# Startup of the attention phase: weight loading, on-chip bf16 casts and a deeper input ring

A Trainium2 kernel in raw Bass for eight cores, reviewed for correctness before it was run.

## The reference

~~~python
import numpy as np
import jax
import jax.numpy as jnp
def _softmax(x, axis=-1):
    return jax.nn.softmax(x, axis=axis)
def _gelu(x):
    return jax.nn.gelu(x, approximate=True)
def _silu(x):
    return jax.nn.silu(x)
def _sigmoid(x):
    return jax.nn.sigmoid(x)
def _layernorm(x, axis=-1, eps=1e-5):
    m = jnp.mean(x, axis=axis, keepdims=True)
    v = jnp.var(x, axis=axis, keepdims=True)
    return (x - m) / jnp.sqrt(v + eps)
def _scatter_add(tgt, idx, src, axis=0):
    return tgt.at[idx].add(src)
def _segment_sum(src, seg, n):
    return jax.ops.segment_sum(src, seg, n)
kernel_name = 'mk_prb_d1_jaxref_1024_09bb2d'
def setup_inputs(seed: int = 0):
    np.random.seed(seed)
    _w = jnp.asarray
    def _L0_attn_setup():
        import jax, jax.numpy as jnp
        from jax import lax
        import numpy as np
        import math
        EMBED_DIM = 1024
        NUM_HEADS = 16
        REDUCTION = 2
        key = jax.random.key(seed)
        ks = jax.random.split(key, 11)
        B, N, C = (2, 4096, EMBED_DIM)
        s = 1.0 / math.sqrt(C)
        return {'x': jax.random.normal(ks[0], (B, N, C), jnp.float32), 'q_w': jax.random.normal(ks[1], (C, C), jnp.float32) * s, 'q_b': jax.random.normal(ks[2], (C,), jnp.float32) * s, 'k_w': jax.random.normal(ks[3], (C, C), jnp.float32) * s, 'k_b': jax.random.normal(ks[4], (C,), jnp.float32) * s, 'v_w': jax.random.normal(ks[5], (C, C), jnp.float32) * s, 'v_b': jax.random.normal(ks[6], (C,), jnp.float32) * s, 'conv_w': jax.random.normal(ks[7], (C, 1, 3), jnp.float32) * 0.5, 'conv_b': jax.random.normal(ks[8], (C,), jnp.float32) * 0.1, 'out_w': jax.random.normal(ks[9], (C, C), jnp.float32) * s, 'out_b': jax.random.normal(ks[10], (C,), jnp.float32) * s}
    _L0_attn_in = _L0_attn_setup()
    def _L0_ffn_setup():
        import jax, jax.numpy as jnp
        import numpy as np
        H = 1024
        I = 4096
        E = 4
        LN_EPS = 1e-12
        def _layer_norm(x, gamma, beta, eps=LN_EPS):
            mu = jnp.mean(x, axis=-1, keepdims=True)
            var = jnp.mean(jnp.square(x - mu), axis=-1, keepdims=True)
            return (x - mu) * jax.lax.rsqrt(var + eps) * gamma + beta
        key = jax.random.key(seed)
        ks = jax.random.split(key, 8)
        B, S = (4, 512)
        scale = 0.02
        return {'hidden_states': jax.random.normal(ks[0], (B, S, H), jnp.float32), 'W_router': jax.random.normal(ks[1], (H, E), jnp.float32) * scale, 'W1': jax.random.normal(ks[2], (E, H, I), jnp.float32) * scale, 'b1': jax.random.normal(ks[3], (E, I), jnp.float32) * scale, 'Wo': jax.random.normal(ks[4], (I, H), jnp.float32) * scale, 'bo': jax.random.normal(ks[5], (H,), jnp.float32) * scale, 'ln_gamma': jnp.ones((H,), jnp.float32), 'ln_beta': jnp.zeros((H,), jnp.float32)}
    _L0_ffn_in = _L0_ffn_setup()
    _d = {
        "L0_attn_x": _L0_attn_in["x"],
        "L0_attn_q_w": _L0_attn_in["q_w"],
        "L0_attn_q_b": _L0_attn_in["q_b"],
        "L0_attn_k_w": _L0_attn_in["k_w"],
        "L0_attn_k_b": _L0_attn_in["k_b"],
        "L0_attn_v_w": _L0_attn_in["v_w"],
        "L0_attn_v_b": _L0_attn_in["v_b"],
        "L0_attn_conv_w": _L0_attn_in["conv_w"],
        "L0_attn_conv_b": _L0_attn_in["conv_b"],
        "L0_attn_out_w": _L0_attn_in["out_w"],
        "L0_attn_out_b": _L0_attn_in["out_b"],
        "L0_ffn_W_router": _L0_ffn_in["W_router"],
        "L0_ffn_W1": _L0_ffn_in["W1"],
        "L0_ffn_b1": _L0_ffn_in["b1"],
        "L0_ffn_Wo": _L0_ffn_in["Wo"],
        "L0_ffn_bo": _L0_ffn_in["bo"],
        "L0_ffn_ln_gamma": _L0_ffn_in["ln_gamma"],
        "L0_ffn_ln_beta": _L0_ffn_in["ln_beta"],
    }
    _x0 = _d["L0_attn_x"]
    _d["L0_attn_x"] = jax.random.normal(jax.random.fold_in(jax.random.key(seed), 1), (16, 2048, 1024), dtype=_x0.dtype)
    del _x0
    return _d
def reference(L0_attn_x, L0_attn_q_w, L0_attn_q_b, L0_attn_k_w, L0_attn_k_b, L0_attn_v_w, L0_attn_v_b, L0_attn_conv_w, L0_attn_conv_b, L0_attn_out_w, L0_attn_out_b, L0_ffn_W_router, L0_ffn_W1, L0_ffn_b1, L0_ffn_Wo, L0_ffn_bo, L0_ffn_ln_gamma, L0_ffn_ln_beta):
    def _L0_attn_ref(x, q_w, q_b, k_w, k_b, v_w, v_b, conv_w, conv_b, out_w, out_b):
        import jax, jax.numpy as jnp
        from jax import lax
        import numpy as np
        import math
        EMBED_DIM = 1024
        NUM_HEADS = 16
        REDUCTION = 2
        B, N, C = x.shape
        H = NUM_HEADS
        D = C // H
        scale = 1.0 / math.sqrt(D)
        q = x @ q_w.T + q_b
        xd = jnp.transpose(x, (0, 2, 1))
        xd = lax.conv_general_dilated(xd, conv_w, window_strides=(REDUCTION,), padding=[(1, 1)], feature_group_count=C, dimension_numbers=('NCH', 'OIH', 'NCH'))
        xd = xd + conv_b[None, :, None]
        xd = jnp.transpose(xd, (0, 2, 1))
        k = xd @ k_w.T + k_b
        v = xd @ v_w.T + v_b
        Nk = k.shape[1]
        q = q.reshape(B, N, H, D).transpose(0, 2, 1, 3)
        k = k.reshape(B, Nk, H, D).transpose(0, 2, 1, 3)
        v = v.reshape(B, Nk, H, D).transpose(0, 2, 1, 3)
        att = jnp.einsum('bhnd,bhmd->bhnm', q, k) * scale
        att = jax.nn.softmax(att, axis=-1)
        out = jnp.einsum('bhnm,bhmd->bhnd', att, v)
        out = out.transpose(0, 2, 1, 3).reshape(B, N, C)
        return out @ out_w.T + out_b
    def _L0_ffn_ref(hidden_states, W_router, W1, b1, Wo, bo, ln_gamma, ln_beta):
        import jax, jax.numpy as jnp
        import numpy as np
        H = 1024
        I = 4096
        E = 4
        LN_EPS = 1e-12
        def _layer_norm(x, gamma, beta, eps=LN_EPS):
            mu = jnp.mean(x, axis=-1, keepdims=True)
            var = jnp.mean(jnp.square(x - mu), axis=-1, keepdims=True)
            return (x - mu) * jax.lax.rsqrt(var + eps) * gamma + beta
        B, S, _ = hidden_states.shape
        x = hidden_states.reshape(-1, H)
        logits = x @ W_router
        expert_idx = jnp.argmax(logits, axis=-1)
        h = jnp.einsum('th,ehi->tei', x, W1) + b1
        h = jax.nn.gelu(h, approximate=False)
        onehot = jax.nn.one_hot(expert_idx, E, dtype=x.dtype)
        intermediate = jnp.einsum('te,tei->ti', onehot, h)
        y = intermediate @ Wo + bo + x
        y = _layer_norm(y, ln_gamma, ln_beta)
        return y.reshape(B, S, H)
    x = L0_attn_x
    xn = _layernorm(x, axis=-1)
    x = x + _L0_attn_ref(xn, L0_attn_q_w, L0_attn_q_b, L0_attn_k_w, L0_attn_k_b, L0_attn_v_w, L0_attn_v_b, L0_attn_conv_w, L0_attn_conv_b, L0_attn_out_w, L0_attn_out_b) + _L0_ffn_ref(xn, L0_ffn_W_router, L0_ffn_W1, L0_ffn_b1, L0_ffn_Wo, L0_ffn_bo, L0_ffn_ln_gamma, L0_ffn_ln_beta)
    return x
~~~

## The kernel before

This version passed the check below.

Parts that the change does not touch are left out, as marked.

~~~python
import numpy as np
import contextlib
import concourse.bass as bass
import concourse.mybir as mybir
from concourse.bass_utils import run_bass_kernel_spmd
F32 = mybir.dt.float32
BF16 = mybir.dt.bfloat16
I32 = mybir.dt.int32
U8 = mybir.dt.uint8
AF = mybir.ActivationFunctionType
ALU = mybir.AluOpType
AX = mybir.AxisListType
N_CORES = 8
D = 1024
CC = 8
NE = 4
NIS = 8
NH = 16
HP = NH // 2
LN1_EPS = 1e-5
LN2_EPS = 1e-12
ENGS = ("sync", "scalar", "vector", "tensor", "gpsimd")
# ... lines 23 to 27 left out
class Emitter:
    def __init__(self):
        self.ops = {e: [] for e in ENGS}
    def emit(self, eng, fn, waits=(), incs=()):
        ws = tuple((s, v) for (s, v) in waits if v and v > 0)
        for s, k in incs:
            s.n += k
        self.ops[eng].append((fn, ws, tuple(incs)))
    def run(self, eng_name, eng):
        for fn, waits, incs in self.ops[eng_name]:
            for s, v in waits:
                eng.wait_ge(s.h, v)
            instr = fn(eng) if fn is not None else None
            for s, k in incs:
                instr.then_inc(s.h, k)
def pack_inputs(inputs):
    f = np.ascontiguousarray
    d = {}
    def packT(w):
        return f(w.T.reshape(CC, 128, D).transpose(1, 0, 2).reshape(128, CC * D))
    d["qwT"] = packT(np.asarray(inputs["L0_attn_q_w"], np.float32))
    d["kwT"] = packT(np.asarray(inputs["L0_attn_k_w"], np.float32))
    d["vwT"] = packT(np.asarray(inputs["L0_attn_v_w"], np.float32))
    d["owT"] = packT(np.asarray(inputs["L0_attn_out_w"], np.float32))
    d["qb"] = f(np.asarray(inputs["L0_attn_q_b"], np.float32).reshape(CC, 128).T)
    d["kb"] = f(np.asarray(inputs["L0_attn_k_b"], np.float32).reshape(CC, 128).T)
    cw = np.asarray(inputs["L0_attn_conv_w"], np.float32).reshape(D, 3)
    d["convw"] = f(cw.reshape(CC, 128, 3).transpose(1, 0, 2).reshape(128, CC * 3))
    d["convb"] = f(np.asarray(inputs["L0_attn_conv_b"], np.float32).reshape(CC, 128).T)
    wr = np.asarray(inputs["L0_ffn_W_router"], np.float32)
    d["wr"] = f(wr.T)
    w1 = np.asarray(inputs["L0_ffn_W1"], np.float32)
    d["w1"] = f(w1.reshape(NE, CC, 128, NIS, 512).transpose(0, 3, 2, 1, 4)
                .reshape(NE * NIS, 128, 4, 1024).transpose(0, 2, 1, 3))
    b1 = np.asarray(inputs["L0_ffn_b1"], np.float32)
    d["b1"] = f(b1.reshape(NE, 32, 128).transpose(0, 2, 1).reshape(NE * 128, 32))
    wo = np.asarray(inputs["L0_ffn_Wo"], np.float32)
    d["wo"] = f(wo.reshape(NIS, 4, 128, D))
    d["rows"] = f(np.stack([
        np.asarray(inputs["L0_ffn_ln_gamma"], np.float32),
# ... lines 68 to 73 left out
    d["tri"] = f(np.triu(np.ones((128, 128), np.float32), 1))
    return d
class Tok:
    def __init__(self):
# ... lines 78 to 81 left out
def build_nc(seq=2048, nb=2, debug=False):
    NT = seq // 128
    KEYS = seq // 2
    NKC = KEYS // 128
    NQB = seq // 512
    NTOK = nb * seq
    TILE = 256
    NF = NTOK // TILE
    NHF = NE - 1
    NJ = NF + NHF
    NSL = 2 * NF + NHF
    UNITS = []
    for u in range(NF):
        UNITS.append(u)
        if u % (NF // NHF) == NF // NHF - 1 and u < NF - 1 and len(UNITS) - u - 1 < NHF - 1:
            UNITS.append(NF + len(UNITS) - u - 1)
    UNITS.append(NJ - 1)
    NW1SLOT = 6
    NPAIR = NQB * HP
    nc = bass.Bass("TRN2", target_bir_lowering=False)
    def din(name, shape, dt=F32):
        return nc.dram_tensor(name, shape, dt, kind="ExternalInput").ap()
    def dint(name, shape, dt):
        return nc.dram_tensor(name, shape, dt, kind="Internal").ap()
    x_d = din("x", [NTOK, D])
    out_d = nc.dram_tensor("out", [NTOK, D], F32, kind="ExternalOutput").ap()
    qwT_d, kwT_d, vwT_d, owT_d = [din(n, [128, CC * D]) for n in ("qwT", "kwT", "vwT", "owT")]
    qb_d, kb_d = din("qb", [128, CC]), din("kb", [128, CC])
    convw_d, convb_d = din("convw", [128, CC * 3]), din("convb", [128, CC])
    wr_d = din("wr", [NE, D])
    w1_d = din("w1", [NE * NIS, 4, 128, 1024])
    b1_d = din("b1", [NE * 128, 32])
    wo_d = din("wo", [NIS, 4, 128, 1024])
    rows_d = din("rows", [5, D])
    tri_d, eye_d = din("tri", [128, 128]), din("eye", [128, 128])
    scrWo = dint("scrWo", [NIS * 128, 4 * D], BF16)
    scrW1 = dint("scrW1", [NE * NIS * 128, CC * 512], BF16)
    xn_d = dint("xn_d", [NTOK + 128, D], F32)
    xa_d = dint("xa_d", [NTOK + 128, D], F32)
    st = contextlib.ExitStack()
    def sb(name, shape, dt):
        return st.enter_context(nc.sbuf_tensor(name, shape, dt))
    def mksem(name):
        return Sem(st.enter_context(nc.semaphore(name)), name)
    sCONST, sCAST, sROW, sRT, sRT2 = [mksem(n) for n in ("sCONST", "sCAST", "sROW", "sRT", "sRT2")]
    sWQ, sWK, sWV, sWO, sWR, sVB = [mksem(n) for n in ("sWQ", "sWK", "sWV", "sWO", "sWR", "sVB")]
    sX = [mksem(f"sX{i}") for i in range(4)]
    sXN = [mksem(f"sXN{i}") for i in range(4)]
    sSTL = [mksem(f"sSTL{i}") for i in range(3)]
    sSTS = [mksem(f"sSTS{i}") for i in range(3)]
    sW1 = [mksem(f"sW1_{i}") for i in range(6)]
    sWo = [mksem(f"sWo{i}") for i in range(NIS)]
    sB1 = [mksem(f"sB1_{i}") for i in range(2)]
    sXG = [mksem(f"sXG{i}") for i in range(3)]
    sXA = [mksem(f"sXA{i}") for i in range(2)]
    sYO = [mksem(f"sYO{i}") for i in range(2)]
    sT, sSC, sV, sG = mksem("sT"), mksem("sSC"), mksem("sV"), mksem("sG")
    own = {"tensor": sT, "scalar": sSC, "vector": sV, "gpsimd": sG}
    E = Emitter()
    K = Tok()
    def op(eng, fn, waits=(), inc=True):
        E.emit(eng, fn, waits=list(waits), incs=[(own[eng], 1)] if inc else [])
        return (own[eng], own[eng].n)
    def dma(eng, fn, sem, waits=()):
        E.emit(eng, fn, waits=list(waits), incs=[(sem, 16)])
        return (sem, sem.n)
    eye_bf = sb("eye_bf", [128, 128], BF16)
    ones64 = sb("ones64", [128, 64], BF16)
    qb_sb = sb("qb_sb", [128, CC], F32)
    kb_sb = sb("kb_sb", [128, CC], F32)
    convw_sb = sb("convw_sb", [128, CC * 3], F32)
    convb_sb = sb("convb_sb", [128, CC], F32)
    texp = sb("texp", [1, NJ], I32)
    perm = sb("perm", [128, NSL], I32)
    masks_all = sb("masks_all", [128, nb * NT * NE], F32)
    lg = sb("lg", [128, NT * NE], F32)
    mtmp = sb("mtmp", [128, NT], F32)
    lst = sb("lst", [128, 4, 12], F32)
    lmv = sb("lmv", [128, 4, 2], F32)
    lrs = sb("lrs", [128, 4, 4], F32)
    mhalf = sb("mhalf", [128, 2], F32)
    b1t = sb("b1t", [128, 2, 32], F32)
    mv = sb("mv", [128, 2, 2], F32)
    bst = sb("bst", [128, 2, 12], F32)
    rsd = sb("rsd", [128, 4], F32)
    def place(name, shape, dt, off):
        with contextlib.ExitStack() as c:
            if off:
                c.enter_context(nc.sbuf_tensor("pad_" + name, [128, off], U8))
            return c.enter_context(nc.sbuf_tensor(name, shape, dt))
    def bank(name, shape, dt, at):
        with contextlib.ExitStack() as c:
            if at:
                c.enter_context(nc.psum_tensor("pad_" + name, [128, at * 512], F32))
            return c.enter_context(nc.psum_tensor(name, shape, dt))
    KB = 1024
    O_QT, O_KT, O_V, O_OW, O_QW, O_VW, O_KW, O_ROWS = [k * KB for k in (0, 32, 48, 64, 80, 96, 112, 128)]
    O_XNT = 144 * KB
    O_XNB = O_XNT + 2 * 8320
    O_P = O_XNB + 4 * KB
    O_OTP = O_P + 8 * KB
    O_RC = O_OTP + 16 * KB
    O_STG = O_RC + 2 * KB
    qT = place("qT", [128, NQB, HP, 512], BF16, O_QT)
    kT = place("kT", [128, HP, KEYS], BF16, O_KT)
    v_sb = place("v_sb", [128, NKC, D], BF16, O_V)
    ow = place("ow", [128, CC * D], BF16, O_OW)
    qw = place("qw", [128, CC * D], BF16, O_QW)
    vw = place("vw", [128, CC * D], BF16, O_VW)
    kw = place("kw", [128, CC * D], BF16, O_KW)
    wrb = place("wrb", [128, NE, D], F32, O_XNT)
    row = [place(f"row{i}", [128, D], F32, O_ROWS + i * 4 * KB) for i in range(4)]
    xnT = [place(f"xnT{i}", [128, CC, 520], BF16, O_XNT + i * 8320) for i in range(2)]
    dump = place("dump", [128, D], F32, O_XNB)
    xnb = [place(f"xnb{i}", [128, D], BF16, O_XNB + i * 2 * KB) for i in range(2)]
    vb_bc = place("vb_bc", [128, D], F32, O_P)
    ctmp = [place(f"ctmp{i}", [128, 256], F32, O_P + 4 * KB + i * KB) for i in range(4)]
    pbuf = [place(f"pbuf{i}", [128, 1024], BF16, O_P + i * 2 * KB) for i in range(4)]
    xd = [place(f"xd{i}", [128, CC, 256], BF16, O_OTP + i * 4 * KB) for i in range(2)]
    otp = [place(f"otp{i}", [128, HP, 512], BF16, O_OTP + i * 8 * KB) for i in range(2)]
    rc = place("rc", [128, 512], F32, O_RC)
    stg = [place(f"stg{i}", [128, D], F32, O_STG + i * 4 * KB) for i in range(3)]
    ps_s = [bank(f"ps_s{i}", [128, 1024], F32, 2 * i) for i in range(2)]
    ps_q = [bank(f"ps_q{i}", [128, 512], F32, i) for i in range(4)]
    ps_a = [bank(f"ps_a{i}", [128, 512], F32, 4 + 2 * i) for i in range(2)]
    ps_m = [bank(f"ps_m{i}", [128, 512], F32, 5 + 2 * i) for i in range(2)]
    ps_t = {i: bank(f"ps_t{i}", [128, CC, 128], BF16, i) for i in (5, 7)}
    m_const = None
    for dst, src in [(eye_bf, eye_d), (qb_sb, qb_d), (kb_sb, kb_d), (convw_sb, convw_d), (convb_sb, convb_d)]:
        m_const = dma("gpsimd", lambda g, d_=dst, s_=src: g.dma_start(d_[:, :], s_[:, :]), sCONST)
    op("vector", lambda v: v.memset(mhalf[:, :], -0.5))
    m_ones = op("vector", lambda v: v.memset(ones64[:, :], 1.0))
    def load_w(dst, src, sem, waits=()):
        return dma("gpsimd", lambda g: g.dma_start(dst[:, :], src[:, :]), sem, waits)
    W = {}
    ring = {"n": 0, "free": [[], [], [], []], "xnb": [[], []]}
    tile_in = {}
    xn_at, xnt_at = {}, {}
    q_last, kv_last, conv_last = {}, {}, {}
    def a_load(gt):
        s_ = ring["n"] % 4
        ring["n"] += 1
        m = dma("sync", lambda s, s_=s_: s.dma_start(row[s_][:, :], x_d[gt * 128:(gt + 1) * 128, :]),
                sX[s_], ring["free"][s_])
        tile_in[gt] = [s_, m]
    def a_stats(gt):
        s_, m = tile_in[gt]
        for h in range(2):
            m2 = op("vector", lambda v, h_=h: v.bn_stats(
                lst[:, s_, 6 * h_:6 * h_ + 6], row[s_][:, h_ * 512:(h_ + 1) * 512]), [m])
        m = op("vector", lambda v: v.bn_aggr(lmv[:, s_, :], lst[:, s_, :]), [m2])
        m = op("vector", lambda v: v.tensor_scalar(
            lrs[:, s_, 0:1], lmv[:, s_, 1:2], LN1_EPS, None, op0=ALU.add), [m])
        m = op("gpsimd", lambda g: g.tensor_tensor(
            lrs[:, s_, 1:2], lrs[:, s_, 0:1], mhalf[:, 0:1], op=ALU.pow), [m])
        m = op("gpsimd", lambda g: g.tensor_scalar(
            lrs[:, s_, 2:3], lmv[:, s_, 0:1], lrs[:, s_, 1:2], -1.0, op0=ALU.mult, op1=ALU.mult), [m])
        tile_in[gt].append(m)
    def a_norm(gt):
        s_, _, m = tile_in[gt]
        x2 = gt % 2
        m2 = op("scalar", lambda s: s.activation(
            xnb[x2][:, :], row[s_][:, :], AF.Identity, bias=lrs[:, s_, 2:3], scale=lrs[:, s_, 1:2]),
            [m] + ring["xnb"][x2] + ([K.router] if gt >= NT else []))
        m1 = op("gpsimd", lambda g: g.tensor_scalar(
            row[s_][:, :], row[s_][:, :], lrs[:, s_, 1:2], lrs[:, s_, 2:3], op0=ALU.mult, op1=ALU.add), [m2])
        xn_at[gt] = dma("sync", lambda s: s.dma_start(xn_d[gt * 128:(gt + 1) * 128, :], row[s_][:, :]),
                        sXN[s_], [m1])
        ring["free"][s_] = [xn_at[gt]]
        tile_in[gt].append(m2)
    def a_transpose(gt, at):
        b, t = divmod(gt, NT)
        blk, q = t // 4, t % 4
        x2, dst = gt % 2, xnT[(t // 4) % 2]
        gb = b * NQB + blk
        m2 = tile_in[gt][3]
        for cc in range(CC):
            m = op("tensor", lambda t_, c=cc: t_.transpose(
                ps_t[at][:, c, :], xnb[x2][:, c * 128:(c + 1) * 128], eye_bf[:, :]),
                ([m2, m_const] + K.bank[at]) if cc == 0 else [], inc=cc == CC - 1)
        ring["xnb"][x2] = [m]
        w = [m]
        if gb >= 2:
            w.append(q_last[gb - 2])
        if b:
# ... lines 267 to 269 left out
        if q == 3:
            xnt_at[gb] = me
    qev, kev, vev = {}, {}, {}
    s_last, pv_last = {}, {}
    qr = [0]
    def acc_bank():
        r = qr[0] % 4
        qr[0] += 1
        return r
    xd_free = [[], []]
    conv_m = {}
    tap = [[], []]
    def conv(b, blk, cc):
        x = xnT[blk % 2]
        i = cc % 2
        gb = b * NQB + blk
        w = [xnt_at[gb], m_const]
        if cc == 0:
            if blk == 0:
                conv_m["edge", gb] = op("vector", lambda v: v.memset(x[:, :, 7:8], 0.0), w)
            else:
                conv_m["edge", gb] = op("vector", lambda v: v.tensor_copy(
                    x[:, :, 7:8], xnT[(blk - 1) % 2][:, :, 519:520]), w)
            w = w + xd_free[blk % 2] + ([pv_last[b - 1]] if b else [])
        w.append(conv_m["edge", gb])
        m = op("scalar", lambda s: s.activation(
            ctmp[2 * i][:, :], x[:, cc, 7:518:2], AF.Identity, bias=convb_sb[:, cc:cc + 1],
            scale=convw_sb[:, 3 * cc:3 * cc + 1]), w + tap[i])
        m = op("vector", lambda v: v.scalar_tensor_tensor(
            ctmp[2 * i + 1][:, :], x[:, cc, 8:519:2], convw_sb[:, 3 * cc + 1:3 * cc + 2], ctmp[2 * i][:, :],
            op0=ALU.mult, op1=ALU.add), [m])
        tap[i] = [m]
        conv_m[gb] = op("vector", lambda v: v.scalar_tensor_tensor(
            xd[blk % 2][:, cc, :], x[:, cc, 9:520:2], convw_sb[:, 3 * cc + 2:3 * cc + 3], ctmp[2 * i + 1][:, :],
            op0=ALU.mult, op1=ALU.add), [m])
    def q_group(b, blk, oc):
        gb = b * NQB + blk
        r = acc_bank()
        for cc in range(CC):
            m = op("tensor", lambda t, c=cc: t.matmul(
                ps_q[r][:, :], qw[:, c * D + oc * 128:c * D + (oc + 1) * 128], xnT[blk % 2][:, c, 8:520],
                start=(c == 0), stop=(c == CC - 1)),
                ([W["q"], xnt_at[gb]] + K.bank[r]) if cc == 0 else [], inc=cc == CC - 1)
        q_last[gb] = m
        w = [m, m_const] + ([s_last[(b - 1, blk)]] if b else [])
        qev[(b, blk)] = op("scalar", lambda s: s.activation(
            qT[:, blk, oc, :], ps_q[r][:, :], AF.Identity, bias=qb_sb[:, oc:oc + 1]), w)
        K.bank[r] = [qev[(b, blk)]]
    def k_group(b, blk, oc):
        gb = b * NQB + blk
        r = acc_bank()
        for cc in range(CC):
            m = op("tensor", lambda t, c=cc: t.matmul(
                ps_q[r][:, 0:256], kw[:, c * D + oc * 128:c * D + (oc + 1) * 128], xd[blk % 2][:, c, :],
                start=(c == 0), stop=(c == CC - 1)),
                ([W["k"], conv_m[gb]] + K.bank[r]) if cc == 0 else [], inc=cc == CC - 1)
        kv_last["k", gb] = m
        w = [m, m_const] + ([s_last[(b - 1, NQB - 1)]] if b else [])
        kev[(b, blk)] = op("scalar", lambda s: s.activation(
            kT[:, oc, blk * 256:(blk + 1) * 256], ps_q[r][:, 0:256], AF.Identity, bias=kb_sb[:, oc:oc + 1]), w)
        K.bank[r] = [kev[(b, blk)]]
    def v_group(b, blk, kt, oh):
        gb = b * NQB + blk
        r = acc_bank()
        for cc in range(CC):
            m = op("tensor", lambda t, c=cc: t.matmul(
                ps_q[r][:, :], xd[blk % 2][:, c, kt * 128:(kt + 1) * 128],
                vw[:, c * D + oh * 512:c * D + (oh + 1) * 512], start=(c == 0), stop=(c == CC - 1)),
                ([W["v"], conv_m[gb]] + K.bank[r]) if cc == 0 else [], inc=cc == CC - 1)
        kv_last["v", gb] = m
        xd_free[blk % 2] = [m]
        w = [m, W["vb"]] + ([pv_last[b - 1]] if b else [])
        vev[(b, blk)] = op("vector", lambda v: v.tensor_tensor(
            v_sb[:, 2 * blk + kt, oh * 512:(oh + 1) * 512], ps_q[r][:, :],
            vb_bc[:, oh * 512:(oh + 1) * 512], op=ALU.add), w)
        K.bank[r] = [vev[(b, blk)]]
    def project(b, order, todo):
        W["vb"] = dma("sync", lambda s: s.dma_start(vb_bc[:, :], rows_d[4:5, :].broadcast_to([128, D])), sVB,
                      [pv_last[b - 1]] if b else [])
        for kind, blk in order:
            for i in range(4 if kind == "v" else 8):
                for fn in todo.get((kind, blk, i), []):
                    fn()
                if kind == "q":
# ... lines 354 to 358 left out
        for e in range(NE):
            W["wr"] = dma("sync", lambda s, e_=e: s.dma_start(
                wrb[:, e_, :], wr_d[e_:e_ + 1, :].broadcast_to([128, D])), sWR,
                [q_last[b * NQB + NQB - 1], conv_m[b * NQB + NQB - 1]])
    def router(b):
        got = {}
        def fetch(t):
            s_ = ring["n"] % 4
            ring["n"] += 1
            gt = b * NT + t
# ... lines 369 to 446 left out
    def attention(b, side):
        NG = NPAIR * NKC
        s_at, e_at, pv_at = {}, {}, {}
        def scores(g):
# ... lines 451 to 457 left out
            for h in range(2):
                m = op("tensor", lambda t, h_=h: t.matmul(
                    ps_s[g % 2][:, h_ * 512:(h_ + 1) * 512],
                    kT[64 * h_:64 * (h_ + 1), hp, kc * 128:(kc + 1) * 128],
                    qT[64 * h_:64 * (h_ + 1), qb, hp, :], start=True, stop=True), w if h == 0 else [], inc=h == 1)
            s_at[g] = m
            s_last[(b, qb)] = m
        def expo(g):
            w = [s_at[g]]
            if g >= 4:
                w.append(pv_at[g - 4])
            elif g == 0:
                w = w + [vev[(b, NQB - 1)], conv_m[b * NQB + NQB - 1]]
            e_at[g] = op("scalar", lambda s: s.activation(
                pbuf[g % 4][:, :], ps_s[g % 2][:, :], AF.Exp, scale=0.125), w)
        def values(g):
# ... lines 474 to 481 left out
            for h in range(2):
                op("tensor", lambda t, h_=h: t.matmul(
                    ps_a[si][64 * h_:64 * (h_ + 1), :], v_sb[:, kc, (2 * hp + h_) * 64:(2 * hp + h_ + 1) * 64],
                    pbuf[g % 4][:, h_ * 512:(h_ + 1) * 512], start=(kc == 0), stop=(kc == NKC - 1)),
                    w if h == 0 else [], inc=False)
            for h in range(2):
                m = op("tensor", lambda t, h_=h: t.matmul(
                    ps_m[si][64 * h_:64 * (h_ + 1), :], ones64[:, :],
                    pbuf[g % 4][:, h_ * 512:(h_ + 1) * 512], start=(kc == 0), stop=(kc == NKC - 1)),
                    inc=h == 1)
            pv_at[g] = m
            pv_last[b] = m
            if kc == NKC - 1:
                m = op("vector", lambda v: v.reciprocal(rc[:, :], ps_m[si][:, :]), [m] + K.rc)
                K.bank[5 + 2 * si] = [m]
                w = [m]
                if qb >= 2:
                    w.append(op_last[(b, qb - 2)])
                elif b:
                    w = w + [op_last[(b - 1, NQB - 2 + qb)], kv_last["v", b * NQB + NQB - 1]]
                else:
                    w.append(kv_last["v", b * NQB + NQB - 1])
                m = op("vector", lambda v: v.tensor_tensor(
                    otp[qb % 2][:, hp, :], ps_a[si][:, :], rc[:, :], op=ALU.mult), w)
                K.bank[4 + 2 * si] = [m]
                otp_at[(b, qb)] = m
                K.rc = [m]
        scores(0)
        scores(1)
        for g in range(NG):
            P, kc = divmod(g, NKC)
            qb, hp = divmod(P, HP)
            if kc == 0 and 2 <= P <= 26 + b or kc == 4 and b and P in (3, 6, 10, 14, 18, 22, 25):
                cast_piece()
            if kc == 0 and P == 4:
                for t in range(3):
                    load_out_x(b * NT + t)
            expo(g)
            if g + 2 < NG:
                scores(g + 2)
            if kc == 5 and qb >= 1:
                out_unit(b, qb - 1, hp, (P + 1) % 2)
            if kc == 1:
                flush_stores()
            side(P, kc)
            values(g)
        for i in range(4):
            K.bank[i] = [e_at[NG - 1]]
    def out_tail(b):
        def unit(u):
            out_unit(b, NQB - 1, u, u % 2)
            flush_stores()
        return [lambda u_=u: unit(u_) for u in range(2 * 4)]
    def route():
        NTT = nb * NT
        NM = NTT * NE
        at = [O_KW]
        def rsb(name, shape, dt=F32):
            t = place("rt_" + name, shape, dt, at[0])
            at[0] += (shape[1] * 4 + 31) // 32 * 32
            return t
        tri = rsb("tri", [128, 128])
        onesf = rsb("ones", [128, 128])
# ... lines 545 to 556 left out
        jf = rsb("jf", [1, 3 * NJ])
        zero = place("rt_zero", [128, D], F32, O_KW + 12 * KB)
        ohl = place("rt_ohl", [128, NTT, 128], BF16, O_ROWS)
        ohr = place("rt_ohr", [128, NTT, 3, NSL], BF16, O_ROWS + 8 * KB)
        def dve(fn, waits=()):
            return op("vector", fn, list(waits) + [(sV, sV.n)])
        m0 = kv_last["k", nb * NQB - 1]
        m_tri = dma("sync", lambda s: s.dma_start(tri[:, :], tri_d[:, :]), sRT, [m0, (sV, sV.n)])
# ... lines 565 to 596 left out
        SH = TILE.bit_length() - 1
        yield "cum"
        def c(k, e=None):
            return cnt[:, k * NE:(k + 1) * NE] if e is None else cnt[:, k * NE + e:k * NE + e + 1]
        NFULL, SPARE, FBASE = [cnt[:, 10 * NE + i:10 * NE + i + 1] for i in range(3)]
        HALVES, FULL, ODD, FPRE, OPRE, OBASE, FSLOT, FROWS, SHIFT = range(1, 10)
# ... lines 603 to 665 left out
        H = NTT // 2
# ... lines 667 to 706 left out
    M = {}
# ... lines 708 to 732 left out
    def by_expert(s, table, base, rows, step):
# ... lines 734 to 738 left out
        return q, bass.AP(tensor=view.tensor, offset=at, ap=view.ap)
    def dyn_load(s, dst, table, base, step):
        q, src = by_expert(s, table, base, 128, step)
        d = s.dma_start(dst, src)
# ... lines 743 to 748 left out
    def load_w1(k):
        j, i = divmod(k, NIS)
        sl = k % NW1SLOT
        if i == 0:
            E.emit("sync", lambda s, j_=j: read_expert(s, j_), waits=[K.texp] if j == 0 else [])
            E.emit("sync", lambda s, j_=j: dyn_load(
                s, b1t[:, j_ % 2, :].bitcast(U8), b1_d.bitcast(U8), 0, 128 * 128),
                waits=[gel[(j - 2, NIS - 1, 1)]] if j >= 2 else [], incs=[(sB1[j % 2], 16)])
            b1_ld[j] = (sB1[j % 2], sB1[j % 2].n)
        E.emit("sync", lambda s, i_=i, sl_=sl: dyn_load(
            s, w1[:, sl_, :].bitcast(U8), scrW1.bitcast(U8), i_ * 128 * CC * 1024, NIS * 128 * CC * 1024),
            waits=[u_done[divmod(k - NW1SLOT, NIS)]] if k >= NW1SLOT else [
                (sCAST, sCAST.n), (q_last[nb * NQB - 1], kv_last["v", nb * NQB - 1], K.perm)[k // 2], K.pads],
            incs=[(sW1[sl], 16)])
        w1_ld[k] = (sW1[sl], sW1[sl].n)
    def gather_x(j):
        for a in halves(j):
# ... lines 766 to 768 left out
            E.emit("gpsimd", lambda g, j_=j, a_=a: g.indirect_dma_start(
                xr[j_ % 3][:, a_, :], None, xn_d[:, :],
                bass.IndirectOffsetOnAxis(col(j_, a_), 0)),
                waits=w, incs=[(sXG[j % 3], 16)])
        xr_ld[j] = (sXG[j % 3], sXG[j % 3].n)
    def gather_a(j, a):
        w = since(xa_free, j, a, 1) if j >= 1 else [M["bet"]] + [(q, q.n) for q in sSTS]
        E.emit("gpsimd", lambda g, j_=j, a_=a: g.indirect_dma_start(
            xa[:, a_, :], None, xa_d[:, :],
            bass.IndirectOffsetOnAxis(col(j_, a_), 0)),
            waits=w, incs=[(sXA[a], 16)])
        xa_ld[(j, a)] = (sXA[a], sXA[a].n)
    def cast_x(j, a):
        c_done[(j, a)] = op("scalar", lambda s: s.copy(xb[:, a, :], xr[j % 3][:, a, :]),
                            [xr_ld[j]] + (since(t_done, j, a, 1) if j else [K.router]))
    def transpose_x(j, a):
        w = [c_done[(j, a)]] + K.bank[3]
        for cc in range(CC):
            E.emit("tensor", lambda t, j_=j, a_=a, c=cc: t.transpose(
                ptr[:, c, :], xb[:, a_, c * 128:(c + 1) * 128], eye_bf[:, :]),
                waits=w if cc == 0 else [], incs=[(sT, 1)] if cc == CC - 1 else [])
        t_done[(j, a)] = (sT, sT.n)
        w = [t_done[(j, a)]]
        if j >= 2:
            w.append(u_done[(j - 2, NIS - 1)])
        E.emit("vector", lambda v, j_=j, a_=a: v.tensor_copy(
            xg[:, j_ % 2, :, a_ * 128:(a_ + 1) * 128], ptr[:, :, :]), waits=w, incs=[(sV, 1)])
        tev[(j, a)] = (sV, sV.n)
        K.bank[3] = [tev[(j, a)]]
    def up(j, i):
        k = j * NIS + i
        n = 128 * len(halves(j))
        for h in range(2):
# ... lines 802 to 805 left out
            for q in range(2):
                ic = 2 * h + q
                for cc in range(CC):
                    E.emit("tensor", lambda t, r_=r, q_=q, ic_=ic, c=cc, j_=j, sl=k % NW1SLOT: t.matmul(
                        pu[r_][:, q_, 0:n], w1[:, sl, c * 512 + ic_ * 128:c * 512 + (ic_ + 1) * 128],
                        xg[:, j_ % 2, c, 0:n], start=(c == 0), stop=(c == CC - 1)),
                        waits=w if (q == 0 and cc == 0) else [],
                        incs=[(sT, 1)] if (q == 1 and cc == CC - 1) else [])
            m = (sT, sT.n)
            u_done[(j, i)] = m
            for q in range(2):
# ... lines 817 to 822 left out
                E.emit("scalar", lambda s, r_=r, q_=q, ic_=ic, i_=i, j_=j, k_=k: s.activation(
                    it[:, k_ % 3, ic_, 0:n], pu[r_][:, q_, 0:n], AF.Gelu,
                    bias=b1t[:, j_ % 2, i_ * 4 + ic_:i_ * 4 + ic_ + 1]),
                    waits=w, incs=[(sSC, 1)] if q == 1 else [])
            gel[(j, i, h)] = (sSC, sSC.n)
            K.bank[r] = [(sSC, sSC.n)]
        if k + NW1SLOT < NJ * NIS:
            load_w1(k + NW1SLOT)
    def down(j, i):
        k = j * NIS + i
        for a in halves(j):
            for oh in range(2):
                for ic in range(4):
# ... lines 836 to 842 left out
                    E.emit("tensor", lambda t, a_=a, o=oh, ic_=ic, i_=i, k_=k: t.matmul(
                        py[:, 2 * a_ + o, :], it[:, k_ % 3, ic_, a_ * 128:(a_ + 1) * 128],
                        wo[:, i_, ic_ * D + o * 512:ic_ * D + (o + 1) * 512],
                        start=(i_ == 0 and ic_ == 0), stop=(i_ == NIS - 1 and ic_ == 3)),
                        waits=w, incs=[(sT, 1)] if (a == halves(j)[-1] and oh == 1 and ic == 3) else [])
        d_done[(j, i)] = (sT, sT.n)
    def finish(j):
        p = j % 2
        def v1(fn, waits=()):
            E.emit("vector", fn, waits=waits, incs=[(sV, 1)])
            return (sV, sV.n)
        for a in halves(j):
# ... lines 855 to 861 left out
        for a in halves(j):
# ... lines 863 to 871 left out
            E.emit("gpsimd", lambda g, a_=a: g.tensor_tensor(
                rsd[:, 2 + a_:3 + a_], rsd[:, a_:a_ + 1], mhalf[:, a_:a_ + 1], op=ALU.pow),
                waits=[m], incs=[(sG, 1)])
            rs[a] = (sG, sG.n)
        for a in halves(j):
# ... lines 877 to 883 left out
            E.emit("gpsimd", lambda g, y_=y, j_=j, a_=a: g.indirect_dma_start(
                out_d[:, :], bass.IndirectOffsetOnAxis(col(j_, a_), 0), y_, None,
                bounds_check=NTOK - 1, oob_is_err=False), waits=[m], incs=[(sYO[p], 16)])
            sc_out[(j, a)] = (sYO[p], sYO[p].n)
            if j + 1 < NJ and a in halves(j + 1):
# ... lines 889 to 895 left out
    def load_wo(i):
        w = s_last[(nb - 1, 2 if i < 3 else 3)] if i < 6 else pv_last[nb - 1]
        wo_ld[i] = dma("gpsimd", lambda g: g.dma_start(wo[:, i, :], scrWo[i * 128:(i + 1) * 128, :]), sWo[i],
                       [w, (sCAST, sCAST.n)])
    def ffn(tail):
# ... lines 901 to 917 left out
                elif i == 2 and j == 0:
                    down(0, 0)
                    down(0, 1)
                elif i >= 2 or i >= 1 and j >= 1:
                    down(j, i - 1)
                if i in (4, 6) and j + 1 < NJ and (i - 4) // 2 in halves(j + 1):
                    transpose_x(j + 1, (i - 4) // 2)
                if i in (3, 5) and j + 1 < NJ and (i - 3) // 2 in halves(j + 1):
                    cast_x(j + 1, (i - 3) // 2)
        down(NJ - 1, NIS - 1)
        finish(NJ - 1)
    def later(todo, at, fn):
        todo.setdefault(at, []).append(fn)
    for t in range(4):
        a_load(t)
    W["q"] = load_w(qw, qwT_d, sWQ)
    a_stats(0)
    for t in range(6):
        if t >= 2:
            a_transpose(t - 2, (5, 7)[t % 2])
        if t < 3:
            a_stats(t + 1)
        if t >= 4:
            a_stats(t)
        a_norm(t)
        if t < 4:
            a_load(t + 4)
    W["k"] = load_w(kw, kwT_d, sWK, [W["q"]])
    todo = {}
    for t in range(2):
        later(todo, ("q", 0, t), lambda t_=t: a_stats(6 + t_))
    for blk, tr, nrm in ((1, (("q", 0, 1), ("q", 0, 3), ("q", 0, 5), ("q", 0, 7)), None),
                         (2, (("k", 1, 0), ("k", 1, 3), ("k", 1, 6), ("v", 1, 1)), (("k", 0, 2), ("k", 0, 4))),
                         (3, (("k", 2, 1), ("k", 2, 4), ("k", 2, 7), ("v", 2, 1)), (("q", 2, 2), ("q", 2, 5)))):
        for t in range(2):
            if nrm:
                later(todo, nrm[t], lambda g_=4 * blk + t: a_norm(g_))
        for t in range(4):
            later(todo, tr[t], lambda g_=4 * blk + t, t_=t: a_transpose(g_, (5, 7)[t_ % 2]))
            if t < 2:
                later(todo, tr[t], lambda g_=4 * blk + t + 2: a_norm(g_))
    for t in range(4):
        later(todo, ("q", 1, t), lambda t_=t: a_load(8 + t_))
        later(todo, ("q", 1, 4 + t), lambda t_=t: a_stats(8 + t_))
        later(todo, ("k", 1, (1, 2, 4, 6)[t]), lambda t_=t: a_load(12 + t_))
        later(todo, (("q", 2, 0), ("q", 2, 3), ("q", 2, 6), ("k", 2, 0))[t], lambda t_=t: a_stats(12 + t_))
    for c in range(CC):
        for blk, at in ((0, ("q", 0, c)), (1, ("k", 0, c)), (2, ("q", 2, c)), (3, ("q", 3, c))):
            later(todo, at, lambda b_=blk, c_=c: conv(0, b_, c_))
    def next_w(name, dst, src, sem, after):
        W[name] = load_w(dst, src, sem, [W[after]])
    later(todo, ("q", 1, 0), lambda: next_w("v", vw, vwT_d, sWV, "k"))
    later(todo, ("k", 1, 0), lambda: next_w("o", ow, owT_d, sWO, "v"))
    for at in (("q", 2, 2), ("q", 2, 6), ("k", 2, 2), ("k", 2, 6), ("v", 2, 1), ("q", 3, 0), ("q", 3, 2), ("q", 3, 4),
               ("q", 3, 6), ("k", 3, 2)):
        later(todo, at, cast_piece)
    project(0, [("q", 0), ("q", 1), ("k", 0), ("v", 0), ("k", 1), ("v", 1),
                ("q", 2), ("k", 2), ("v", 2), ("q", 3), ("k", 3), ("v", 3)], todo)
    r0 = router(0)
    def side0(P, kc):
        if P == 0 and kc == 2:
            next(r0)
        elif P >= 3 and kc in (2, 3, 6) and "k1" not in M and not next(r0, False):
            M["k1"] = True
            for t in range(4):
                a_load(NT + t)
        gt = NT + P - (NPAIR - 5)
        if kc == 4 and P >= NPAIR - 5 and P < NPAIR - 1:
            a_stats(gt)
        elif kc == 4 and P == NPAIR - 1:
            a_norm(gt - 1)
        if kc == 3 and P >= NPAIR - 4 and P < NPAIR - 1:
            a_norm(gt - 1)
        elif kc == 6 and P >= NPAIR - 4:
            a_transpose(gt - 1, 5 + 2 * ((P + 1) % 2))
            a_load(gt + 3)
    attention(0, side0)
    todo = {}
    for blk in range(NQB):
        groups = [("q", blk, g) for g in range(8)] + [("k", blk, g) for g in range(8)] + [("v", blk, g) for g in range(4)]
        for c in range(CC):
            later(todo, groups[c], lambda b_=blk, c_=c: conv(1, b_, c_))
        for t in range(4):
            gt = NT + 4 * (blk + 1) + t
            if blk < NQB - 1:
                later(todo, groups[(2, 6, 9, 11)[t]], lambda g_=gt: a_stats(g_))
                later(todo, groups[(6, 9, 13, 15)[t]], lambda g_=gt: a_norm(g_))
                later(todo, groups[(8, 12, 16, 18)[t]], lambda g_=gt, t_=t: a_transpose(g_, (5, 7)[t_ % 2]))
            if blk < NQB - 2:
                later(todo, groups[(8, 12, 16, 18)[t]], lambda g_=gt: a_load(g_ + 4))
    for blk in range(NQB):
        for at in (("q", blk, 4), ("k", blk, 0), ("k", blk, 6)):
            later(todo, at, cast_piece)
    for u, fn in enumerate(out_tail(0)):
        later(todo, ("q", 0, u + 1) if u < 7 else ("k", 0, 0), fn)
# ... lines 1013 to 1044 left out
    ffn(out_tail(1))
    E.emit("sync", None, waits=[(sYO[0], sYO[0].n), (sYO[1], sYO[1].n)])
    with nc.Block() as blk:
        blk.sync(lambda e: E.run("sync", e))
# ... lines 1049 to 1073 left out
~~~

## The change

The change shortens the start of the kernel. The q and k projection weights are loaded as eight contiguous fp32 pieces each on the sync queue, into SBUF that is not yet in use, and are cast to bf16 by the vector, scalar and gpsimd engines. The input row ring grows from four to eight slots for the first batch by borrowing the output staging buffers and part of `otp[1]`. The layernorm statistics and normalisation of the second block move into the first q projection, and the k casts go into the first two q projections.

~~~diff
--- before.py
+++ after.py
@@ -43,9 +43,9 @@
 def pack_inputs(inputs):
     f = np.ascontiguousarray
     d = {}
     def packT(w):
-        return f(w.T.reshape(CC, 128, D).transpose(1, 0, 2).reshape(128, CC * D))
+        return f(w.T.reshape(CC, 128, D))
     d["qwT"] = packT(np.asarray(inputs["L0_attn_q_w"], np.float32))
     d["kwT"] = packT(np.asarray(inputs["L0_attn_k_w"], np.float32))
     d["vwT"] = packT(np.asarray(inputs["L0_attn_v_w"], np.float32))
     d["owT"] = packT(np.asarray(inputs["L0_attn_out_w"], np.float32))
@@ -104,9 +104,9 @@
     def dint(name, shape, dt):
         return nc.dram_tensor(name, shape, dt, kind="Internal").ap()
     x_d = din("x", [NTOK, D])
     out_d = nc.dram_tensor("out", [NTOK, D], F32, kind="ExternalOutput").ap()
-    qwT_d, kwT_d, vwT_d, owT_d = [din(n, [128, CC * D]) for n in ("qwT", "kwT", "vwT", "owT")]
+    qwT_d, kwT_d, vwT_d, owT_d = [din(n, [CC, 128, D]) for n in ("qwT", "kwT", "vwT", "owT")]
     qb_d, kb_d = din("qb", [128, CC]), din("kb", [128, CC])
     convw_d, convb_d = din("convw", [128, CC * 3]), din("convb", [128, CC])
     wr_d = din("wr", [NE, D])
     w1_d = din("w1", [NE * NIS, 4, 128, 1024])
@@ -123,11 +123,12 @@
         return st.enter_context(nc.sbuf_tensor(name, shape, dt))
     def mksem(name):
         return Sem(st.enter_context(nc.semaphore(name)), name)
     sCONST, sCAST, sROW, sRT, sRT2 = [mksem(n) for n in ("sCONST", "sCAST", "sROW", "sRT", "sRT2")]
-    sWQ, sWK, sWV, sWO, sWR, sVB = [mksem(n) for n in ("sWQ", "sWK", "sWV", "sWO", "sWR", "sVB")]
-    sX = [mksem(f"sX{i}") for i in range(4)]
-    sXN = [mksem(f"sXN{i}") for i in range(4)]
+    sWV, sWO, sWR, sVB = [mksem(n) for n in ("sWV", "sWO", "sWR", "sVB")]
+    sWP = [mksem(f"sWP{i}") for i in range(CC)]
+    sX = [mksem(f"sX{i}") for i in range(8)]
+    sXN = [mksem(f"sXN{i}") for i in range(8)]
     sSTL = [mksem(f"sSTL{i}") for i in range(3)]
     sSTS = [mksem(f"sSTS{i}") for i in range(3)]
     sW1 = [mksem(f"sW1_{i}") for i in range(6)]
     sWo = [mksem(f"sWo{i}") for i in range(NIS)]
@@ -155,11 +156,11 @@
     perm = sb("perm", [128, NSL], I32)
     masks_all = sb("masks_all", [128, nb * NT * NE], F32)
     lg = sb("lg", [128, NT * NE], F32)
     mtmp = sb("mtmp", [128, NT], F32)
-    lst = sb("lst", [128, 4, 12], F32)
-    lmv = sb("lmv", [128, 4, 2], F32)
-    lrs = sb("lrs", [128, 4, 4], F32)
+    lst = sb("lst", [128, 8, 12], F32)
+    lmv = sb("lmv", [128, 8, 2], F32)
+    lrs = sb("lrs", [128, 8, 4], F32)
     mhalf = sb("mhalf", [128, 2], F32)
     b1t = sb("b1t", [128, 2, 32], F32)
     mv = sb("mv", [128, 2, 2], F32)
     bst = sb("bst", [128, 2, 12], F32)
@@ -188,10 +189,13 @@
     ow = place("ow", [128, CC * D], BF16, O_OW)
     qw = place("qw", [128, CC * D], BF16, O_QW)
     vw = place("vw", [128, CC * D], BF16, O_VW)
     kw = place("kw", [128, CC * D], BF16, O_KW)
+    qwf = place("qwf", [128, CC * D], F32, O_VW)
+    kwf = place("kwf", [128, CC * D], F32, O_V)
     wrb = place("wrb", [128, NE, D], F32, O_XNT)
-    row = [place(f"row{i}", [128, D], F32, O_ROWS + i * 4 * KB) for i in range(4)]
+    row = [place(f"row{i}", [128, D], F32, o) for i, o in enumerate(
+        [O_ROWS + 4 * KB * k for k in range(4)] + [O_STG + 4 * KB * k for k in range(3)] + [O_OTP + 12 * KB])]
     xnT = [place(f"xnT{i}", [128, CC, 520], BF16, O_XNT + i * 8320) for i in range(2)]
     dump = place("dump", [128, D], F32, O_XNB)
     xnb = [place(f"xnb{i}", [128, D], BF16, O_XNB + i * 2 * KB) for i in range(2)]
     vb_bc = place("vb_bc", [128, D], F32, O_P)
@@ -211,17 +215,33 @@
         m_const = dma("gpsimd", lambda g, d_=dst, s_=src: g.dma_start(d_[:, :], s_[:, :]), sCONST)
     op("vector", lambda v: v.memset(mhalf[:, :], -0.5))
     m_ones = op("vector", lambda v: v.memset(ones64[:, :], 1.0))
     def load_w(dst, src, sem, waits=()):
-        return dma("gpsimd", lambda g: g.dma_start(dst[:, :], src[:, :]), sem, waits)
+        return dma("gpsimd", lambda g: g.dma_start(
+            dst.rearrange("p (c d) -> p c d", c=CC), src.rearrange("c p d -> p c d")), sem, waits)
     W = {}
-    ring = {"n": 0, "free": [[], [], [], []], "xnb": [[], []]}
+    piece = {}
+    def load_piece(dst, src, c):
+        piece[c] = dma("sync", lambda s: s.dma_start(
+            dst[:, c * D:(c + 1) * D], src[c, :, :]), sWP[c])
+    def cast_w(name, dst, src, c, waits=()):
+        o, i = dst[:, c * D:(c + 1) * D], src[:, c * D:(c + 1) * D]
+        eng = ("vector", "scalar", "gpsimd")[c % 3]
+        if eng == "scalar":
+            m = op(eng, lambda s: s.copy(o, i), [piece[c]] + list(waits))
+        else:
+            m = op(eng, lambda e: e.tensor_copy(o, i), [piece[c]] + list(waits))
+        W[name] = W.get(name, []) + [m]
+    ring = {"n": 0, "free": [[] for _ in range(8)], "xnb": [[], []]}
     tile_in = {}
     xn_at, xnt_at = {}, {}
     q_last, kv_last, conv_last = {}, {}, {}
     def a_load(gt):
-        s_ = ring["n"] % 4
-        ring["n"] += 1
+        if gt < NT:
+            s_ = gt % 8
+        else:
+            s_ = ring["n"] % 4
+            ring["n"] += 1
         m = dma("sync", lambda s, s_=s_: s.dma_start(row[s_][:, :], x_d[gt * 128:(gt + 1) * 128, :]),
                 sX[s_], ring["free"][s_])
         tile_in[gt] = [s_, m]
     def a_stats(gt):
@@ -308,9 +328,9 @@
         for cc in range(CC):
             m = op("tensor", lambda t, c=cc: t.matmul(
                 ps_q[r][:, :], qw[:, c * D + oc * 128:c * D + (oc + 1) * 128], xnT[blk % 2][:, c, 8:520],
                 start=(c == 0), stop=(c == CC - 1)),
-                ([W["q"], xnt_at[gb]] + K.bank[r]) if cc == 0 else [], inc=cc == CC - 1)
+                (W["q"] + [xnt_at[gb]] + K.bank[r]) if cc == 0 else [], inc=cc == CC - 1)
         q_last[gb] = m
         w = [m, m_const] + ([s_last[(b - 1, blk)]] if b else [])
         qev[(b, blk)] = op("scalar", lambda s: s.activation(
             qT[:, blk, oc, :], ps_q[r][:, :], AF.Identity, bias=qb_sb[:, oc:oc + 1]), w)
@@ -321,9 +341,9 @@
         for cc in range(CC):
             m = op("tensor", lambda t, c=cc: t.matmul(
                 ps_q[r][:, 0:256], kw[:, c * D + oc * 128:c * D + (oc + 1) * 128], xd[blk % 2][:, c, :],
                 start=(c == 0), stop=(c == CC - 1)),
-                ([W["k"], conv_m[gb]] + K.bank[r]) if cc == 0 else [], inc=cc == CC - 1)
+                (W["k"] + [conv_m[gb]] + K.bank[r]) if cc == 0 else [], inc=cc == CC - 1)
         kv_last["k", gb] = m
         w = [m, m_const] + ([s_last[(b - 1, NQB - 1)]] if b else [])
         kev[(b, blk)] = op("scalar", lambda s: s.activation(
             kT[:, oc, blk * 256:(blk + 1) * 256], ps_q[r][:, 0:256], AF.Identity, bias=kb_sb[:, oc:oc + 1]), w)
@@ -499,9 +519,9 @@
                     w.append(op_last[(b, qb - 2)])
                 elif b:
                     w = w + [op_last[(b - 1, NQB - 2 + qb)], kv_last["v", b * NQB + NQB - 1]]
                 else:
-                    w.append(kv_last["v", b * NQB + NQB - 1])
+                    w = w + [kv_last["v", b * NQB + NQB - 1]] + ring["free"][7]
                 m = op("vector", lambda v: v.tensor_tensor(
                     otp[qb % 2][:, hp, :], ps_a[si][:, :], rc[:, :], op=ALU.mult), w)
                 K.bank[4 + 2 * si] = [m]
                 otp_at[(b, qb)] = m
@@ -514,8 +534,9 @@
             if kc == 0 and 2 <= P <= 26 + b or kc == 4 and b and P in (3, 6, 10, 14, 18, 22, 25):
                 cast_piece()
             if kc == 0 and P == 4:
                 for t in range(3):
+                    stg_free[t] = stg_free[t] + ring["free"][4 + t]
                     load_out_x(b * NT + t)
             expo(g)
             if g + 2 < NG:
                 scores(g + 2)
@@ -929,25 +950,33 @@
     def later(todo, at, fn):
         todo.setdefault(at, []).append(fn)
     for t in range(4):
         a_load(t)
-    W["q"] = load_w(qw, qwT_d, sWQ)
+    for c in range(CC):
+        load_piece(qwf, qwT_d, c)
+    for t in range(4, 8):
+        a_load(t)
+    for c in range(CC):
+        load_piece(kwf, kwT_d, c)
+    wcast = {2: (0, 2), 3: (1, 3, 5), 4: (4, 6), 5: (7,)}
     a_stats(0)
     for t in range(6):
         if t >= 2:
             a_transpose(t - 2, (5, 7)[t % 2])
+        for c in wcast.get(t, ()):
+            cast_w("q", qw, qwf, c)
         if t < 3:
             a_stats(t + 1)
-        if t >= 4:
-            a_stats(t)
-        a_norm(t)
         if t < 4:
-            a_load(t + 4)
-    W["k"] = load_w(kw, kwT_d, sWK, [W["q"]])
+            a_norm(t)
     todo = {}
+    for t in range(4):
+        later(todo, ("q", 0, (0, 1, 3, 4)[t]), lambda t_=t: a_stats(4 + t_))
     for t in range(2):
-        later(todo, ("q", 0, t), lambda t_=t: a_stats(6 + t_))
-    for blk, tr, nrm in ((1, (("q", 0, 1), ("q", 0, 3), ("q", 0, 5), ("q", 0, 7)), None),
+        later(todo, ("q", 0, (1, 2)[t]), lambda t_=t: a_norm(4 + t_))
+    for c in range(CC):
+        later(todo, ("q", 0, c) if c < 4 else ("q", 1, c - 4), lambda c_=c: cast_w("k", kw, kwf, c_, W["q"]))
+    for blk, tr, nrm in ((1, (("q", 0, 3), ("q", 0, 4), ("q", 0, 6), ("q", 0, 7)), None),
                          (2, (("k", 1, 0), ("k", 1, 3), ("k", 1, 6), ("v", 1, 1)), (("k", 0, 2), ("k", 0, 4))),
                          (3, (("k", 2, 1), ("k", 2, 4), ("k", 2, 7), ("v", 2, 1)), (("q", 2, 2), ("q", 2, 5)))):
         for t in range(2):
             if nrm:
@@ -964,11 +993,11 @@
     for c in range(CC):
         for blk, at in ((0, ("q", 0, c)), (1, ("k", 0, c)), (2, ("q", 2, c)), (3, ("q", 3, c))):
             later(todo, at, lambda b_=blk, c_=c: conv(0, b_, c_))
     def next_w(name, dst, src, sem, after):
-        W[name] = load_w(dst, src, sem, [W[after]])
-    later(todo, ("q", 1, 0), lambda: next_w("v", vw, vwT_d, sWV, "k"))
-    later(todo, ("k", 1, 0), lambda: next_w("o", ow, owT_d, sWO, "v"))
+        W[name] = load_w(dst, src, sem, after)
+    later(todo, ("q", 0, 2), lambda: next_w("v", vw, vwT_d, sWV, W["q"]))
+    later(todo, ("k", 1, 0), lambda: next_w("o", ow, owT_d, sWO, W["k"] + [W["v"]]))
     for at in (("q", 2, 2), ("q", 2, 6), ("k", 2, 2), ("k", 2, 6), ("v", 2, 1), ("q", 3, 0), ("q", 3, 2), ("q", 3, 4),
                ("q", 3, 6), ("k", 3, 2)):
         later(todo, at, cast_piece)
     project(0, [("q", 0), ("q", 1), ("k", 0), ("v", 0), ("k", 1), ("v", 1),
~~~

## The check

The check is the build for the chip, then a run in the instruction-level simulator with its race detector on. The run must end, and the outputs must be finite and agree with the reference within bounds. The ways it can end:

A. it passes
B. a data race: two accesses to the same memory (SBUF, PSUM or DRAM) that nothing orders, a PSUM bank conflict among them
C. a semaphore race: a wait that different increments can meet, or an increment or clear that is not ordered with a wait and can change what the wait sees
D. deadlock or hang: instructions wait on each other for ever, whether the build finds the cycle, the simulator stops, or the run times out
E. NaN or inf turns up in an output or on the way
F. wrong values: finite, but they differ from the reference by more than the check allows
G. a read of memory that was never written or still holds another tile's data, or an access out of bounds
H. the build refuses the kernel: no space, an operand or instruction that the hardware rules do not allow, or a check of the builder such as low-precision accumulation
I. the chip stops the program with an error

## The review, before the run

**Borrowed weight space.** `qwf` is 32 KB at 96–128 KB, over `vw` and `kw`. `kwf` is 32 KB at 48–80 KB, over `v_sb` and `ow`. Each region that is overwritten later needs an order:
- `kw` is written by the k casts over pieces 4–7 of `qwf`. Every k cast waits on the whole of `W["q"]`. The lambda reads that list when it runs, after all eight q casts of `wcast` were emitted.
- `vw` is loaded by `next_w("v", ..., W["q"])`, so it also waits for all q casts.
- `ow` waits on `W["k"] + [W["v"]]` at `("k", 1, 0)`. The last k cast is emitted at `("q", 1, 3)`, which is earlier in the order q0, q1, k0, v0, k1, so the list is complete.
- `v_sb` is written by the vector add in `v_group` with no direct wait on the k casts. That add waits for its matmul, and the in-order tensor queue already waited on all of `W["k"]` in `k_group` of block 0. The order is transitive and sound.

**Piece semaphores.** `piece[c]` is overwritten by the second `load_piece` loop, so q casts wait for `sWP[c] >= 32`, which is both loads. That is slower than needed, but it is the full total of two DMAs of 16. No cast waits for the ambiguous value 16.

**Row ring.** Tiles 0–15 use slot `gt % 8`. Tiles 8–15 wait on `ring["free"]`, set by `a_norm` of tiles 0–7. Those are all emitted by `("q", 0, 4)`, before `a_load(8)` at `("q", 1, 0)`. The counter now stands at 0 rather than 16 when the router starts. Both are 0 modulo 4, so the router and second batch use the same slots as before. `lst`, `lmv` and `lrs` were widened to eight. Reuse of a slot is ordered through the load, the earlier xn store and both readers.

**Rows 4–6 on `stg`.** At P == 4 `stg_free[t]` gains `ring["free"][4 + t]` before `load_out_x`. In batch 1 these tokens are old and already met.

**Row 7 at `O_OTP + 12 KB`.** It misses `xd` (0–8 KB) and covers `otp[1]`, head pairs 4–7. The batch 0 branch for `qb < 2` adds `ring["free"][7]`.

**Router fetch from `xn_d`.** Its waits are not shown. Tiles 4–7 and 12–15 now store on `sXN[4..7]`. Even without a wait on `xn_at`, sync waits for the stores of tiles 4–7 in `a_load(12..15)`. The vector engine waits on slot 7 at its first `otp` write, and `load_out_x` covers slots 4–6 at P == 4.

**Order within `todo`.** `a_stats(6)` and `a_norm(6)` share `("q", 0, 3)`, with the stats inserted first. `a_transpose(4)` precedes `a_norm(6)`, so `xnb` is free. Tiles 5 and 7 follow the same pattern. `xnt_at[1]` is set at `("q", 0, 7)`, before q1.

**Deadlock.** Every shown wait names a token emitted earlier, and queues run in emission order, so no cycle can form. The first sixteen piece loads and eight row loads have no waits.

**Layout and numerics.** `w.T.reshape(CC, 128, D)` with `src[c, :, :]` into columns `c*D` gives the same SBUF image as the old packing. The v and o loads permute `c p d -> p c d`, also the same image. The bf16 cast only changes engine.

**Space.** The small tensors grow by 288 bytes. The shown layout ends near 209.8 KB of 1000 bytes (about 205 KiB), below the roughly 208 KiB that the Trainium skill's SBUF page gives as usable. Semaphores rise from 52 to 66, below the 256 on the core, of which some are reserved.

**Least trust.** `dst.rearrange(...)` is called on the SBUF tensor itself where the old code used `dst[:, :]`. The rearrangement is documented for tensors, so it should build. Next come the hidden waits in the router and `load_out_x`.

Chances: A 85%, B 5%, C 1%, D 1%, E 0.5%, F 2%, G 1%, H 4%, I 0.5%.

Forecast: A.

## The result

The version passed the check. It also gave the right result on a Trainium2 chip.

## Why

The pass is a single run of the whole version, so no single wait was tested by leaving it out. The small slips named below follow from the code and were not run.

**fp32 pieces under later bf16 weights.** `qwf` spans 96–128 KB, so `vw` lies on its pieces 0–3 and `kw` on its pieces 4–7. `cast_w("k", kw, kwf, c_, W["q"])` and `next_w("v", vw, vwT_d, sWV, W["q"])` both sit inside lambdas. `W["q"]` is therefore read when the lambda runs, after `wcast` has emitted all eight q casts.

The list matters because the casts rotate over three engines. A token of the last cast alone is the scalar engine's, which itself casts only pieces 1, 4 and 7. That wait would not by itself order the k casts that write over pieces 5 and 6 of `qwf`, or the v load over piece 3, after the reads by the vector and gpsimd engines.

**`kwf` under `v_sb` and `ow`.** The `ow` load waits on `W["k"] + [W["v"]]` at `("k", 1, 0)`, and the last k cast is emitted at `("q", 1, 3)`. Moved ahead of that point, the list would be short, and it would not cover those of pieces 4–7 of `kwf` whose cast was still to be emitted.

The write to `v_sb` names no cast. It waits for its own matmul, which follows on the tensor queue the k matmuls that waited on `W["k"] + [conv_m[gb]]`. The order q0, q1, k0, v0 puts all eight casts before the first `k_group`.

**`sWP[c]` with two loads.** Each semaphore receives 16 from the q piece and 16 from the k piece, and no wait orders the two DMAs. The DMA page of the Trainium skill says that a wait for the first 16 can then be met partly by the second transfer. Both loops of `load_piece` run before any `cast_w`, so `piece[c]` holds 32, the full total, whenever a cast reads it. Casting q from tokens kept after the first loop would have waited for the unsafe 16. The price is that a q cast also waits for the k piece of the same index; the cost in time was not shown.

**Borrowed row slots.** Slots 4–6 lie on `stg`, and slot 7 on head pairs 4–7 of `otp[1]`. The output side picks up the last stores through `stg_free[t] = stg_free[t] + ring["free"][4 + t]` and through `+ ring["free"][7]` in the batch 0 branch. Dropping the second would leave the first writes of those head pairs with no order named in the printed lines against the xn store of tile 15. `xd` ends at 8 KB of that region, so the convolution never meets slot 7.

**Ring reuse.** Tiles 8–15 wait on the xn stores of tiles 0–7. Their `a_norm` calls are all emitted by `("q", 0, 4)`, and `a_load(8)` comes at `("q", 1, 0)`. The statistics tensors grew to eight entries with the ring. Left at four, slots 4–7 would index past them.

**Values.** The new packing and `c p d -> p c d` put the same element at the same SBUF column as before.

**Not settled.** The waits in the router's fetch, in `load_out_x` and in the gathers of `xn_d` lie in lines left out. At the end of batch 0's projection, `ring["free"][0]` to `[3]` belong to tiles 8–11, where they used to belong to tiles 12–15. A reader of `xn_d` that leaned only on those four tokens would have lost its order against the stores of tiles 12–15. The clean race check shows that some other wait covers them, but not which one.

## On a chip

The chip run also gave the right result, but a right result there does not show that an order is enforced, since a race may miss its window. The Trainium skill's DMA page reports stale words on trn2 when two DMAs in flight share a semaphore and the wait is for less than the full count; here the code waits for all 32. Whether the start became faster is shown by nothing above.

## The review in hindsight

The forecast was right. The steps that decided it were reading each token list at the moment its lambda runs, and counting `sWP[c]` to 32: "No cast waits for the ambiguous value 16."

One step is not proved by the printed lines. For the router's reads of `xn_d` the review offered a fallback: "The vector engine waits on slot 7 at its first `otp` write, and `load_out_x` covers slots 4–6 at P == 4." A wait on the vector queue does not by itself order a DMA issued from another queue. In `side0` the router is also first stepped at P == 0 and again from P >= 3, before P == 4. So the printed lines do not show that the fallback covers the stores of tiles 12–15; that depends on when the router reads those tiles and on the waits in the lines left out.

The review did list the hidden router waits among the places of least trust, so the forecast did not hang on the fallback alone. Its first place of least trust, `dst.rearrange(...)`, built without complaint.

## What to carry to other kernels

When a ring is deepened or staging space borrowed, list every later owner of those bytes and find the wait that joins its first write to the last borrowed read. Check too which readers got an order from the old ring by accident, since a token of slot i now covers fewer tiles. When work is split over several engines, check that the consumer is ordered after each of them, by a token or through another wait, and that a token list is read after the last one is emitted. When two DMAs that no wait orders share a semaphore and can both still be in flight at a wait, check that the wait asks for their full sum.
